# Conditioned mixing, gated state-space block and centroid-routed feed-forward layer

A Trainium2 kernel in raw Bass, and a series of changes to it. Each change is traced through the code, then its result is given.

Each engine has a `Queue` that records ops and waits in program order, and `emit` turns every event kind into one counting semaphore. `stage(n)` issues the ten projections of unit n on `pe`, their evacuation and SiLU on `act`, and the convolution taps on `dve`, interleaved with the last part of unit n - 1. Operands are split into a high and a low float32r part, so most products are three matmuls accumulated in one of the PSUM banks named `PP`, `PT`, `PG`, `PY` and `PO`. Small buffers such as `y`, `gmt`, `dtx` and `yss` have two slots chosen by `i % 2`, and waits on events of earlier tiles guard their reuse. After the stages, a loop over 16 token tiles runs the feed-forward layer and its centroid softmax.

## The inputs

The reference program's inputs, by name, type and shape:

~~~text
x: float32 [64, 32, 512]
cond_128: float32 [64, 128]
fside_S_0: float32 [32]
L0_cond_W0: float32 [128, 128]
L0_cond_b0: float32 [128]
L0_cond_W1: float32 [128, 128]
L0_cond_b1: float32 [128]
L0_cond_W2: float32 [128, 8]
L0_cond_b2: float32 [8]
L0_cond_weight: float32 [8, 32, 32, 1]
L0_cond_bias_k: float32 [8, 32]
L0_attn_in_proj_w: float32 [10304, 512]
L0_attn_conv_weight: float32 [6144, 4]
L0_attn_conv_bias: float32 [6144]
L0_attn_dt_bias: float32 [64]
L0_attn_A_log: float32 [64]
L0_attn_D: float32 [64]
L0_attn_norm_weight: float32 [4096]
L0_attn_out_proj_w: float32 [512, 4096]
L0_cond2_weight: float32 [32, 8, 9]
L0_cond2_c_weight: float32 [32, 128]
L0_ffn_weight: float32 [512, 512]
L0_ffn_bias: float32 [512]
L0_ffn_centroids: float32 [64, 512]
L0_ffn_assignments: int32 [512]
~~~

## The kernel

This version passes the check below. Parts that the changes do not touch are left out, as marked.

~~~python
from contextlib import ExitStack
import concourse.bass as bass
from concourse import mybir
from concourse.alu_op_type import AluOpType as ALU
F32 = mybir.dt.float32
FR = mybir.dt.float32r
I32 = mybir.dt.int32
ACT = mybir.ActivationFunctionType
AX = mybir.AxisListType
NT = 16
NS = 32
XP = 520
RW = 3
RO = 2
C_ID, C_U, C_GM, C_WM, C_ONE, C_R, C_V, C_B4, C_T16, C_IOTA, C_END = 0, 128, 256, 384, 512, 640, 768, 800, 804, 820, 821
P_CW, P_CB, P_D, P_NW, P_B0, P_B1, P_DTB, P_AL, P_END = 0, 192, 240, 272, 304, 305, 306, 307, 308
GELU_IN = 128 + 128 + 64 + 8
class Queue:
    def __init__(self, book, step=1):
        self.items, self.book = [], book
    def wait(self, kind, key):
        self.items.append(("wait", kind, key))
    def op(self, fn, kind=None, key=None, step=1):
        if kind is not None:
            events = self.book.setdefault(kind, {})
            assert key not in events, (kind, key)
            events[key] = (len(events) + 1) * step
        self.items.append(("op", fn, kind, step))
    def emit(self, eng, sems):
        seen = {}
        for it in self.items:
            if it[0] == "wait":
                v = self.book[it[1]][it[2]]
                if seen.get(it[1], 0) < v:
                    eng.wait_ge(sems[it[1]], v)
                    seen[it[1]] = v
            else:
                ins = it[1](eng)
                if it[2] is not None:
                    ins.then_inc(sems[it[2]], it[3])
def adaln_attn_ffn_kernel(nc, x, emb, gin, b2, wbank, biask, w_in, w_dt, w_out, prm, cst, cw2, ctxw, cbias,
                          w_ffn, b_ffn, asg, out):
    ctx = ExitStack()
    with ctx:
        def sb(name, shape, dt=F32):
            return ctx.enter_context(nc.sbuf_tensor(name, shape, dt))
# ... lines 47 to 85 left out
        C = sb("C", [128, C_END])
        P = sb("P", [128, P_END])
        AW = sb("AW", [128, NT, 32])
# ... lines 89 to 99 left out
        PS = ctx.enter_context(nc.psum_tensor("PS", [128, 8, 512], F32))
        PP, PT, PG, PY, PO = (0, 1), 2, 3, (4, 5), (6, 7)
# ... lines 102 to 105 left out
        def bc(a, *shape):
            return a.to_broadcast(list(shape))
# ... lines 108 to 119 left out
        def load_w(u, m):
            q = 10 * u + m
            if q >= RW:
                qq = q - RW
                sp.wait("w_lo", (qq // 10, qq % 10))
                sp.wait("w_hi", (qq // 10, qq % 10))
            sp.op(lambda e: e.dma_start(rw[:, q % RW, :], w_in[(10 * (u % 8) + m)]), f"ld_w{q % RW}", (u, m), 16)
        def load_o(u, j):
            q = 4 * u + j
            if q >= RO:
                qq = q - RO
                sp.wait("o_lo", (qq // 4, qq % 4))
                sp.wait("o_hi", (qq // 4, qq % 4))
            sp.op(lambda e: e.dma_start(ro[:, q % RO, :], w_out[4 * (u % 8) + j]), f"ld_o{q % RO}", (u, j), 16)
# ... lines 134 to 142 left out
        def split_w_hi(u, m):
            q = 10 * u + m
            act.wait(f"ld_w{q % RW}", (u, m))
            if u >= 1:
                act.wait("proj", (2 * u - 1, m))
            act.op(lambda e: e.copy(wh[:, m, :], rw[:, q % RW, :]), "w_hi", (u, m))
        def split_w_lo(u, m):
            q = 10 * u + m
            pool.wait("w_hi", (u, m))
            pool.op(lambda e: e.tensor_tensor(wl[:, m, :], rw[:, q % RW, :], f(wh[:, m, :]), ALU.subtract), "w_lo", (u, m))
        def split_o_hi(u, j):
            q, c = 4 * u + j, P_NW + 4 * (u % 8) + j
            act.wait(f"ld_o{q % RO}", (u, j))
            if u >= 1:
                act.wait("O", (2 * u - 1, 3))
            act.op(lambda e: e.mul(oh[:, j, :], ro[:, q % RO, :], P[:, c:c + 1]), "o_hi", (u, j))
        def split_o_lo(u, j):
            q, c = 4 * u + j, P_NW + 4 * (u % 8) + j
            dve.wait("o_hi", (u, j))
            dve.op(lambda e: e.scalar_tensor_tensor(out=ol[:, j, :], in0=ro[:, q % RO, :], scalar=P[:, c:c + 1],
                                                    in1=f(oh[:, j, :]), op0=ALU.mult, op1=ALU.subtract), "o_lo", (u, j))
        dve.op(lambda e: e.memset(acc[:, :, 0:4], 0.0), "pad", 0)
        dve.op(lambda e: e.memset(acc[:, :, 516:520], 0.0), "pad", 1)
        dve.op(lambda e: e.memset(scol[:, 0:1], 1.0), "sc", 0)
        dve.op(lambda e: e.memset(scol[:, 1:2], -3.0e38), "sc", 1)
        dve.wait("sc", 1)
        dve.op(lambda e: e.memset(scol[64:128, 1:2], -120.0), "sc", 2)
        dve.op(lambda e: e.memset(mh[:, :], -0.5), "sc", 3)
        dve.wait("ld_c", 0)
        dve.op(lambda e: e.tensor_copy(uf[:, :], C[:, C_U:C_U + 128]), "uf", 0)
        W0, W1, eT, W2 = gin_t[:, 0:128], gin_t[:, 128:256], gin_t[:, 256:320], gin_t[:, 320:328]
        h1, h2 = yg[:, 0:64], yg[:, 64:128]
        pe.wait("ld_g", 0)
        pe.op(lambda e: e.matmul(PS[:, PT, 0:64], W0, eT, start=True, stop=True), "mlp", 0)
        act.wait("mlp", 0)
        act.wait("ld_p", 0)
        act.op(lambda e: e.activation(h1, PS[:, PT, 0:64], ACT.Gelu, bias=P[:, P_B0:P_B0 + 1]), "mlpa", 0)
        pe.wait("mlpa", 0)
        pe.op(lambda e: e.matmul(PS[:, PG, 0:64], W1, h1, start=True, stop=True), "mlp", 1)
        act.wait("mlp", 1)
        act.op(lambda e: e.activation(h2, PS[:, PG, 0:64], ACT.Gelu, bias=P[:, P_B1:P_B1 + 1]), "mlpa", 1)
        pe.wait("mlpa", 1)
        pe.op(lambda e: e.matmul(PS[0:64, PT, 0:8], h2, W2, start=True, stop=True), "mlp", 2)
        dve.wait("mlp", 2)
        dve.wait("ld_b2", 0)
        lg, eb, att, nm1, sm1, rc1 = sm[:, 8:16], sm[:, 16:24], sm[:, 24:32], sm[:, 32:33], sm[:, 33:34], sm[:, 34:35]
        dve.op(lambda e: e.tensor_tensor(lg, PS[0:64, PT, 0:8], b2t, ALU.add), "sx", 0)
        dve.wait("sx", 0)
        dve.op(lambda e: e.tensor_reduce(nm1, lg, AX.X, ALU.max, negate=True), "sx", 1)
# ... lines 192 to 208 left out
        dve.wait("mix", 0)
        dve.op(lambda e: e.tensor_copy(big[:, 4096:4224], PS[:, PY[0], 0:128]), "mx", 0)
        dve.wait("mix", 1)
        dve.op(lambda e: e.tensor_copy(attT, PS[0:8, PY[1], 0:64]), "mx", 1)
        pe.wait("mx", 1)
        pe.op(lambda e: e.matmul(PS[0:64, PG, 64:96], attT, bkt, start=True, stop=True), "mix", 2)
        dve.wait("mix", 2)
        dve.op(lambda e: e.tensor_copy(agb[:, :], PS[0:64, PG, 64:96]), "mx", 2)
        dve.wait("ld_wb", 0)
        dve.wait("mx", 0)
        for c in range(4):
            tmp = big[:, 1024 * c:1024 * c + 1024].rearrange("p (t o k) -> p t o k", t=4, o=32)
# ... lines 221 to 229 left out
        dve.wait("rate", 0)
        dve.wait("sc", 3)
        dve.op(lambda e: e.tensor_scalar(scol[64:128, 0:1], s4[64:128, 1:2], -1.0, None, ALU.mult), "al", 1)
        act.wait("ld_wd", 0)
# ... lines 234 to 236 left out
        def X_dve(T):
            if T >= 1:
                dve.wait("X", T - 1)
            dve.wait("aw", T // 4)
            dve.op(lambda e: e.tensor_tensor(
                bd[:, :].rearrange("p (b o) -> p b o", b=4), bc(AW[:, T:T + 1, :], 128, 4, 32),
                bc(C[:, C_B4:C_B4 + 4].rearrange("p (b o) -> p b o", o=1), 128, 4, 32), ALU.mult), "bd", T)
            dve.wait("mx", 2)
            dve.op(lambda e: e.tensor_tensor(
                ab[:, :].rearrange("p (b o) -> p b o", b=4), bc(agb[:, :].rearrange("p (u o) -> p u o", u=1), 64, 4, 32),
                bc(C[0:64, C_ID + 4 * T:C_ID + 4 * T + 4].rearrange("p (b o) -> p b o", o=1), 64, 4, 32), ALU.mult), "ab", T)
        def X_pe(T, free):
            pe.wait("bd", T)
            pe.wait("ab", T)
            pe.wait(f"ld_x{T // 4}", 0)
            for w in free:
                pe.wait(*w)
            for k in range(4):
                pe.op(lambda e, k=k: e.matmul(PS[:, PT, 128 * k:128 * k + 128], acc[:, T, 4 + 128 * k:132 + 128 * k],
                                              bd[:, :], start=True, stop=False))
                fn = lambda e, k=k: e.matmul(PS[:, PT, 128 * k:128 * k + 128], C[0:64, C_ONE:C_ONE + 128], ab[:, :],
                                             start=False, stop=True)
                pe.op(fn, "X", T) if k == 3 else pe.op(fn)
        def X_split(T, dst_h=None):
            a = 128 * (T % 8)
            src = PS[:, PT, :].rearrange("p (k t) -> p k t", k=4)
            act.wait("X", T)
            act.op(lambda e: e.copy(xh[:, :, a:a + 128], src), "xh", T)
            dve.wait("xh", T)
            dve.op(lambda e: e.tensor_tensor(xl[:, :, a:a + 128], src, f(xh[:, :, a:a + 128]), ALU.subtract), "xl", T)
        def D_pe(b):
            a = 512 * (b % 2)
            pe.wait("wd", 0)
            pe.wait("wdl", 0)
            pe.wait("xl", 4 * b + 3)
            n = 0
            for k in range(4):
                for w, v in ((wdh, xh), (wdh, xl), (wdl, xh)):
                    fn = lambda e, k=k, w=w, v=v, n=n: e.matmul(PS[:, PT, :], w[:, 128 * k:128 * k + 128], v[:, k, a:a + 512],
                                                                start=(n == 0), stop=(n == 11))
                    pe.op(fn, "D", b) if n == 11 else pe.op(fn)
                    n += 1
        v0, v1, v2, v3 = (big[:, 6144 + 512 * i:6656 + 512 * i] for i in range(4))
        def D_chain(b, prev_y=None):
            st = [0]
            def step(fn):
                dve.op(fn, "dch", (b, st[0]))
                dve.wait("dch", (b, st[0]))
                st[0] += 1
            act.wait("D", b)
            if b >= 1:
                act.wait("DT", b - 1)
            if prev_y is not None:
                act.wait("Y", (prev_y, 3))
            act.op(lambda e: e.activation(v0, PS[:, PT, :], ACT.Identity, bias=P[:, P_DTB:P_DTB + 1]), "dv", b)
            dve.wait("dv", b)
            step(lambda e: e.scalar_tensor_tensor(out=v1, in0=v0, scalar=-1.0, in1=v0, op0=ALU.mult, op1=ALU.min))
# ... lines 294 to 306 left out
            dve.wait("al", 1)
            dve.op(lambda e: e.tensor_scalar(v1, v3, scol[:, 0:1], scol[:, 1:2], ALU.mult, ALU.max), "dsp", b)
        def DT_pe(b, free):
            pe.wait("dsp", b)
            pe.wait("dv", b)
            for w in free:
                pe.wait(*w)
            for i in range(4):
                fn = lambda e, i=i: e.transpose(PS[:, PT, 128 * i:128 * i + 128], v1[:, 128 * i:128 * i + 128], ident)
                pe.op(fn, "DT", b) if i == 3 else pe.op(fn)
        def DT_split(b):
            a = 4 * (b % 2)
            src = PS[:, PT, :].rearrange("p (i c) -> p i c", i=4)
            act.wait("DT", b)
            act.op(lambda e: e.copy(dtt[:, a:a + 4, :], src[:, :, 0:64]), "dtt", b)
            act.op(lambda e: e.copy(ah[:, a:a + 4, :], src[:, :, 64:128]), "ah", b)
            dve.wait("ah", b)
            dve.op(lambda e: e.tensor_tensor(al[:, a:a + 4, :], src[:, :, 64:128], f(ah[:, a:a + 4, :]), ALU.subtract), "alo", b)
        shared = [("mx", 2)]
        def who(n):
            return n // 16, (n % 16) // 2, n % 2
        def proj(n, m):
            half, g, tb = who(n)
            u, q, a = n // 2, 10 * n + m, 512 * (n % 2)
            pe.wait("w_hi", (u, m))
            pe.wait("w_lo", (u, m))
            pe.wait("xl", 4 * (2 * half + tb) + 3)
            if q >= 2:
                pe.wait("ev", divmod(q - 2, 10))
            bank = PP[q % 2]
            i = 0
            for k in range(4):
                for w, v in ((wh, xh), (wh, xl), (wl, xh)):
                    fn = lambda e, k=k, w=w, v=v, i=i: e.matmul(PS[:, bank, :], w[:, m, 128 * k:128 * k + 128],
                                                                v[:, k, a:a + 512], start=(i == 0), stop=(i == 11))
                    pe.op(fn, "proj", (n, m)) if i == 11 else pe.op(fn)
                    i += 1
        def evac(n, m):
# ... lines 345 to 348 left out
            if m < 6:
                z = 6 * n + m
                if z >= 2:
                    act.wait("tap", (*divmod(z - 2, 6), 2))
                    act.wait("silu", divmod(z - 2, 6))
                c = 6 * g + m
                if z == 0:
                    act.wait("mx", 1)
                    act.wait("aw", 3)
                    act.wait("mix", 2)
# ... lines 359 to 363 left out
            else:
                if n >= 1:
                    act.wait("yg", (n - 1, 3))
                act.op(lambda e: e.activation(gate[:, m - 6, :], PS[:, bank, :], ACT.Silu), "ev", (n, m))
        def taps(n, m):
            half, g, tb = who(n)
            z, c = 6 * n + m, 6 * g + m
            cv = cb[:, z % 2, :].rearrange("p (s t) -> p s t", t=32)
            pv = pb[:, z % 2, :].rearrange("p (s t) -> p s t", t=32)
            dve.wait("ev", (n, m))
            for i, d in enumerate((1, 2, 3)):
                w = P[:, P_CW + 4 * c + 3 - d:P_CW + 4 * c + 4 - d]
                dve.op(lambda e, d=d, w=w: e.scalar_tensor_tensor(out=cv[:, :, d:32], in0=pv[:, :, 0:32 - d], scalar=w,
                                                                  in1=cv[:, :, d:32], op0=ALU.mult, op1=ALU.add),
                       "tap", (n, m, i))
                if i < 2:
                    dve.wait("tap", (n, m, i))
        def silu(n, m):
            z = 6 * n + m
            act.wait("tap", (n, m, 2))
            if m < 2:
                if n >= 1:
                    act.wait("G", (n - 1, 3))
                dst = (Bs, Cs)[m]
            else:
                if n >= 1:
                    act.wait("T", (n - 1, 3))
                    act.wait("xsd", (n - 1, 3))
                dst = xs[:, m - 2, :]
            act.op(lambda e: e.activation(dst, cb[:, z % 2, :], ACT.Silu), "silu", (n, m))
        def xsd_op(n, j):
            half, g, tb = who(n)
            act.wait("silu", (n, 2 + j))
            if n >= 1:
                act.wait("y", (n - 1, 3))
            c = P_D + 4 * g + j
            act.op(lambda e: e.mul(xsd[:, j, :], xs[:, j, :], P[:, c:c + 1]), "xsd", (n, j))
        def av(n):
            half, g, tb = who(n)
            b = 2 * half + tb
            pool.wait("dtt", b)
            pool.wait("ah", b)
            pool.wait("alo", b)
            if n >= 1:
                pool.wait("O", (n - 1, 3))
            for src, dst, kind in ((ah, avh, "avh"), (al, avl, "avl")):
                pool.op(lambda e, src=src, dst=dst: e.tensor_tensor(
                    dst.rearrange("p (i h t) -> p i h t", i=4, h=8),
                    bc(f(src[:, 4 * tb:4 * tb + 4, 8 * g:8 * g + 8]).rearrange("p i (h o) -> p i h o", o=1), 128, 4, 8, 32),
                    bc(C[:, C_V:C_V + 32].rearrange("p (a b t) -> p a b t", a=1, b=1), 128, 4, 8, 32), ALU.mult), kind, n)
        def seg(n):
            pe.wait("avh", n)
            pe.wait("avl", n)
            pe.wait("uf", 0)
            for r in range(2):
                if n >= 1:
                    pe.wait("acc", (n - 1, 2 + r))
                pe.op(lambda e, r=r: e.matmul(PS[:, PO[r], :], uf[:, :], avh[:, 512 * r:512 * r + 512], start=True, stop=False))
                pe.op(lambda e, r=r: e.matmul(PS[:, PO[r], :], uf[:, :], avl[:, 512 * r:512 * r + 512], start=False, stop=True),
                      "seg", (n, r))
        def expo(n):
            for r in range(2):
                act.wait("seg", (n, r))
                if n >= 1:
                    act.wait("M", (n - 1, 3))
                act.op(lambda e, r=r: e.activation(Lt[:, 512 * r:512 * r + 512], PS[:, PO[r], :], ACT.Exp), "L", (n, r))
        def A(n, i):
            z, a = 4 * n + i, 128 * i
            if i == 0 and n in block_at:
                pe.wait("ah", block_at[n])
                pe.wait("alo", block_at[n])
            for m in range(6):
                pe.wait("silu", (n, m))
            if z >= 1:
                pe.wait("dtx", divmod(z - 1, 4))
            for j in range(4):
                fn = lambda e, j=j: e.transpose(PS[:, PT, 128 * j:128 * j + 128], xs[:, j, a:a + 128], ident)
                pe.op(fn, "T", (n, i)) if j == 3 else pe.op(fn)
            pe.wait(*shared[0])
            shared[0] = ("Gm", (n, i))
            pe.op(lambda e: e.matmul(PS[:, PG, 128 * (i % 2):128 * (i % 2) + 128], Bs[:, a:a + 128], Cs[:, a:a + 128],
                                     start=True, stop=True), "G", (n, i))
        def A_dve(n, i):
            half, g, tb = who(n)
            z, r = 4 * n + i, i % 2
            dve.wait("T", (n, i))
            dve.wait("dtt", 2 * half + tb)
            if z >= 2:
                dve.wait("Y", divmod(z - 2, 4))
            dve.op(lambda e: e.tensor_tensor(
                dtx[:, r, :].rearrange("p (h c) -> p h c", h=8), PS[:, PT, :].rearrange("p (h c) -> p h c", h=8),
                bc(dtt[:, 4 * tb + i, 8 * g:8 * g + 8].rearrange("p (h o) -> p h o", o=1), 128, 8, 64), ALU.mult), "dtx", (n, i))
            dve.wait("G", (n, i))
            if z >= 2:
                dve.wait("M", divmod(z - 2, 4))
            dve.op(lambda e: e.tensor_tensor(gmt[:, r, :], PS[:, PG, 128 * r:128 * r + 128], C[:, C_GM:C_GM + 128], ALU.mult),
                   "Gm", (n, i))
            dve.wait("L", (n, i // 2))
            if i == 0 and n in block_at:
                dve.wait("DT", block_at[n])
            dve.wait("Gm", (n, i))
            dve.op(lambda e: e.tensor_tensor(
                Mb[:, r], bc(Lt[:, 256 * i:256 * i + 256].rearrange("p (h o t) -> p h o t", h=8, o=1), 128, 8, 4, 32),
                bc(gmt[:, r, :].rearrange("p (o q t) -> p o q t", o=1, q=4), 128, 8, 4, 32), ALU.mult), "M", (n, i))
        def Y(n, i):
            z, r = 4 * n + i, i % 2
            pe.wait("M", (n, i))
            pe.wait("dtx", (n, i))
            if z >= 2:
                pe.wait("y", divmod(z - 2, 4))
            for h in range(8):
                c = 64 * (h % 2)
                fn = lambda e, h=h, c=c: e.matmul(PS[c:c + 64, PY[r], 128 * (h // 2):128 * (h // 2) + 128],
                                                  dtx[:, r, 64 * h:64 * h + 64], Mb[:, r, h], start=True, stop=True)
                pe.op(fn, "Y", (n, i)) if h == 7 else pe.op(fn)
        def y_dve(n, i):
            z, r, a = 4 * n + i, i % 2, 128 * i
            dve.wait("Y", (n, i))
            for j in range(4):
                dve.wait("xsd", (n, j))
            if z >= 2:
                dve.wait("yq", divmod(z - 2, 4))
                dve.wait("yg", divmod(z - 2, 4))
            dve.op(lambda e: e.tensor_tensor(y[:, r, :].rearrange("p (j t) -> p j t", j=4),
                                             PS[:, PY[r], :].rearrange("p (j t) -> p j t", j=4),
                                             xsd[:, :, a:a + 128], ALU.add), "y", (n, i))
            dve.wait("y", (n, i))
            for m in range(6, 10):
                dve.wait("ev", (n, m))
            if z >= 1:
                dve.wait("yl", divmod(z - 1, 4))
            dve.op(lambda e: e.tensor_tensor(yg[:, :].rearrange("p (j t) -> p j t", j=4),
                                             y[:, r, :].rearrange("p (j t) -> p j t", j=4),
                                             gate[:, :, a:a + 128], ALU.mult), "yg", (n, i))
        def y_act(n, i):
            z, r = 4 * n + i, i % 2
            act.wait("y", (n, i))
            if z >= 1:
                act.wait("ys1", divmod(z - 1, 4))
            act.op(lambda e: e.activation(yq[:, :], y[:, r, :], ACT.Square), "yq", (n, i))
            act.wait("yg", (n, i))
            act.wait("seg", (n, 1))
            if z >= 2:
                act.wait("O", divmod(z - 2, 4))
            act.op(lambda e: e.copy(yh[:, r, :], yg[:, :]), "yh", (n, i))
        def y_pool(n, i):
            z, r = 4 * n + i, i % 2
            pool.wait("yq", (n, i))
            if z >= 1:
                pool.wait("ys2", divmod(z - 1, 4))
            pool.op(lambda e: e.tensor_tensor(ysum[:, :], yq[:, 0:256], yq[:, 256:512], ALU.add), "ys1", (n, i))
            pool.wait("ys1", (n, i))
            if z >= 2:
                pool.wait("S", divmod(z - 2, 4))
            pool.op(lambda e: e.tensor_tensor(yss[:, r, :], ysum[:, 0:128], ysum[:, 128:256], ALU.add), "ys2", (n, i))
            pool.wait("yh", (n, i))
            pool.op(lambda e: e.tensor_tensor(yl[:, r, :], yg[:, :], f(yh[:, r, :]), ALU.subtract), "yl", (n, i))
        def S(n, i):
            z, r = 4 * n + i, i % 2
            pe.wait("ys2", (n, i))
            pe.wait(*shared[0])
            shared[0] = ("var", (n, i))
            pe.op(lambda e: e.matmul(PS[:, PG, 256 + 128 * r:384 + 128 * r], yss[:, r, :], C[:, C_ONE:C_ONE + 128],
                                     start=True, stop=True), "S", (n, i))
        def rstd_dve(n, i):
            z, r = 4 * n + i, i % 2
            dve.wait("S", (n, i))
            if z >= 4:
                dve.wait("rs", divmod(z - 4, 4))
            dve.op(lambda e: e.tensor_scalar(vr[:, i:i + 1], PS[:, PG, 256 + 128 * r:257 + 128 * r], 1.0 / 512.0, 1e-5,
                                             ALU.mult, ALU.add), "var", (n, i))
        def rstd_pool(n, i):
            z = 4 * n + i
            pool.wait("var", (n, i))
            pool.wait("sc", 3)
            if z >= 4:
                pool.wait("acc", divmod(z - 4, 4))
            pool.op(lambda e: e.tensor_tensor(rs[:, i:i + 1], vr[:, i:i + 1], mh[:, 0:1], ALU.pow), "rs", (n, i))
        def O(n, i):
            z, r, u = 4 * n + i, i % 2, n // 2
            pe.wait("yh", (n, i))
            pe.wait("yl", (n, i))
            pe.wait("o_lo", (u, 3))
            if i < 2:
                pe.wait("L", (n, i))
            if z >= 2:
                pe.wait("acc", divmod(z - 2, 4))
            q = 0
            for j in range(4):
                for v, w in ((yh, oh), (yh, ol), (yl, oh)):
                    fn = lambda e, j=j, v=v, w=w, q=q: e.matmul(PS[:, PO[r], :], v[:, r, 128 * j:128 * j + 128], w[:, j, :],
                                                                start=(q == 0), stop=(q == 11))
                    pe.op(fn, "O", (n, i)) if q == 11 else pe.op(fn)
                    q += 1
        def add_out(n, i):
            half, g, tb = who(n)
            T, r = 8 * half + 4 * tb + i, i % 2
            dve.wait("O", (n, i))
            dve.wait("rs", (n, i))
            dve.wait("X", T)
            if n >= 2 and g >= 1:
                dve.wait("acc", (n - 2, i))
            dve.op(lambda e: e.scalar_tensor_tensor(out=acc[:, T, 4:516], in0=PS[:, PO[r], :], scalar=rs[:, i:i + 1],
                                                    in1=acc[:, T, 4:516], op0=ALU.mult, op1=ALU.add), "acc", (n, i))
        for m in range(10):
# ... lines 569 to 577 left out
        DT_split(0)
        block_at = {0: 1, 15: 2, 16: 3}
        def X_tile(T, n):
            free = [("xl", T - 1)]
            if n == 0:
                free += [("alo", 0), ("ah", 0)]
            else:
                free.append(("dtx", (n - 1, 3)))
            X_dve(T)
            X_pe(T, free)
            X_split(T)
        def stage(n):
            real, prev = n < NS, n >= 1
            b = block_at.get(n)
            for m in range(10 if real else 7):
                if prev:
                    if m == 0:
                        y_dve(n - 1, 0)
                        y_act(n - 1, 0)
                        y_pool(n - 1, 0)
                        A_dve(n - 1, 3)
                        y_dve(n - 1, 1)
                        y_act(n - 1, 1)
                        y_pool(n - 1, 1)
                    if m == 1:
                        y_dve(n - 1, 2)
                    if m == 2:
                        y_act(n - 1, 2)
                        y_pool(n - 1, 2)
                        y_dve(n - 1, 3)
                    if m == 3:
                        y_act(n - 1, 3)
                        y_pool(n - 1, 3)
                    if 2 <= m <= 5:
                        rstd_dve(n - 1, m - 2)
                        rstd_pool(n - 1, m - 2)
                        add_out(n - 1, m - 2)
                if real:
                    if m == 7:
                        A_dve(n, 0)
                    if m == 8:
                        A_dve(n, 1)
                    if m == 9:
                        A_dve(n, 2)
                    if m == 6:
                        av(n)
                if b is not None and m <= 1:
                    X_tile(4 * b + 2 * m, n)
                if real:
                    proj(n, m)
                    evac(n, m)
                    if m < 6:
                        taps(n, m)
                    if 1 <= m <= 6:
                        silu(n, m - 1)
                    if m == 6:
                        xsd_op(n, 0)
                        xsd_op(n, 1)
                    if m in (7, 8):
                        xsd_op(n, m - 5)
                    if n % 2 == 0 and m >= 6:
                        split_o_hi(n // 2, m - 6)
                        split_o_lo(n // 2, m - 6)
                    if n % 2 == 1 and n < NS - 1:
                        split_w_hi(n // 2 + 1, m)
                        split_w_lo(n // 2 + 1, m)
                if b is not None:
                    if m <= 1:
                        X_tile(4 * b + 2 * m + 1, n)
                    if m == 2:
                        D_pe(b)
                        D_chain(b, n - 1 if prev else None)
                if prev:
                    if m == 0:
                        Y(n - 1, 2)
                    if m == 1:
                        Y(n - 1, 3)
                    if 1 <= m <= 4:
                        S(n - 1, m - 1)
                        O(n - 1, m - 1)
                if real:
                    if m == 6:
                        if b is not None:
                            DT_pe(b, [])
                            DT_split(b)
                        A(n, 0)
                    if m == 7:
                        seg(n)
                        expo(n)
# ... lines 667 to 677 left out
        sp.wait("y", (end_n, 3))
        sp.wait("yg", (end_n, 3))
        sp.wait("Y", (end_n, 3))
        sp.op(lambda e: e.dma_start(cwr, cw2), "ld_cw", 0, 16)
# ... lines 682 to 695 left out
        act.op(lambda e: e.copy(fh, raw), "fh", 0)
        pool.wait("fh", 0)
        pool.op(lambda e: e.tensor_tensor(fl, raw, f(fh), ALU.subtract), "fl", 0)
        dve.wait("ld_cw", 0)
        dve.wait("w_lo", (15, 9))
# ... lines 701 to 703 left out
        pe.wait("ld_cx", 0)
        pe.wait("alo", 3)
        pe.wait("dtx", (end_n, 3))
        pe.op(lambda e: e.matmul(PS[0:64, PT, 0:32], fin[:, 32:96], fin[:, 0:32], start=True, stop=True), "cx", 0)
# ... lines 708 to 750 left out
        def x3_ops(T):
# ... lines 752 to 758 left out
            if T >= 2:
                dve.wait("x3l", T - 2)
            dve.op(lambda e: e.tensor_tensor(x3v, src, bc(cxr[T // 4][:, 128 * (T % 4):128 * (T % 4) + 128].rearrange("p (o t) -> p o t", o=1),
                                                          128, 4, 128), ALU.add), "x3", T)
            act.wait("x3", T)
            if T >= 8:
                act.wait("ff", T - 8)
            act.op(lambda e: e.copy(xh[:, :, a:a + 128], x3v), "x3h", T)
            pool.wait("x3h", T)
            pool.op(lambda e: e.tensor_tensor(xl[:, :, a:a + 128], x3v, f(xh[:, :, a:a + 128]), ALU.subtract), "x3l", T)
        def ffn(T):
            a, r = 128 * (T % 8), T % 2
            banks = (PY, PO)[r]
            pe.wait("x3l", T)
            pe.wait("fl", 0)
            if T >= 2:
                pe.wait("dn", (T - 2, 1))
                pe.wait("se", T - 2)
            else:
                pe.wait("y" if T == 0 else "acc", (end_n, 3))
            for c in range(2):
                q = 0
                for k in range(4):
                    for v, w in ((xh, fh), (xh, fl), (xl, fh)):
                        fn = lambda e, k=k, v=v, w=w, q=q, c=c: e.matmul(PS[:, banks[c], 0:288], v[:, k, a:a + 128],
                                                                         w[:, k, 288 * c:288 * c + 288],
                                                                         start=(q == 0), stop=(q == 11))
                        pe.op(fn, "ff", T) if (q == 11 and c == 1) else pe.op(fn)
                        q += 1
        def ffn_ops(T):
            r = T % 2
            banks = (PY, PO)[r]
            lgt = PS[:, banks[1], 224:288]
            nm, sx, rc = s4[:, 2 + r:3 + r], s4[:, 4 + r:5 + r], s4[:, 6 + r:7 + r]
            d = spots[T]
            dve.wait("ff", T)
            if T >= 1:
                dve.wait("fn", T - 1)
                dve.wait("q", T - 1)
            dve.op(lambda e: e.tensor_reduce(s4[:, 0:1], lgt, AX.X, ALU.max), "fm", T)
            dve.wait("fm", T)
            dve.op(lambda e: e.tensor_scalar(nm, s4[:, 0:1], -10.0, None, ALU.mult), "fn", T)
            act.wait("fn", T)
            if T >= 2:
                act.wait("pm", T - 2)
                act.wait("qm", T - 2)
            act.op(lambda e: e.activation(ex[:, r, :], lgt, ACT.Exp, bias=nm, scale=10.0, accum_out=sx), "se", T)
            dve.wait("ld_bf", 0)
            if T == 0:
                dve.wait("fl", 0)
                dve.wait("cr", 3)
                dve.wait("w2c", 0)
                dve.wait("oh0", 0)
                dve.wait("Y", (end_n, 3))
            dve.op(lambda e: e.tensor_tensor(d[:, 0:288], PS[:, banks[0], 0:288], bB[:, 0:288], ALU.add), "dn", (T, 0))
            dve.wait("se", T)
            dve.op(lambda e: e.tensor_tensor(d[:, 288:512], PS[:, banks[1], 0:224], bB[:, 288:512], ALU.add), "dn", (T, 1))
            dve.wait("se", T)
            dve.op(lambda e: e.reciprocal(rc, sx), "frc", T)
            dve.wait("frc", T)
            dve.op(lambda e: e.tensor_scalar(ex[:, r, :], ex[:, r, :], rc, None, ALU.mult), "pp", T)
            dve.wait("pp", T)
            dve.wait("pm", T - 1)
            dve.op(lambda e: e.tensor_tensor(pmx[:, :], pmx[:, :], ex[:, r, :], ALU.max), "pm", T)
            dve.op(lambda e: e.tensor_reduce(s4[:, 1:2], ex[:, r, :], AX.X, ALU.max), "qm", T)
            dve.wait("qm", T)
            dve.op(lambda e: e.tensor_scalar(qs[:, T:T + 1], s4[:, 1:2], 0.01, None, ALU.is_gt), "q", T)
        for T in range(NT + 1):
# ... lines 827 to 829 left out
            if T >= 1:
                ffn(T - 1)
                ffn_ops(T - 1)
        pe.wait("pm", NT - 1)
        pe.wait("cxr", 3)
        pe.op(lambda e: e.transpose(PS[0:64, PT, 0:128], pmx[:, :], ident), "pt", 0)
        dve.wait("pt", 0)
        csel = gmt[0:64, 0, 0:128]
        dve.op(lambda e: e.tensor_reduce(sm[:, 40:41], PS[0:64, PT, 0:128], AX.X, ALU.max), "cs", 0)
        dve.wait("cs", 0)
        dve.op(lambda e: e.tensor_scalar(csel, bc(sm[:, 40:41], 64, 128), 0.01, None, ALU.is_gt), "cs", 1)
        pe.wait("cs", 1)
        pe.wait("oh1", 0)
        pe.wait("var", (end_n, 3))
        pe.op(lambda e: e.matmul(PS[:, PG, :], csel, ohf, start=True, stop=True), "rsel", 0)
        rowm = yg[:, :]
        dve.wait("rsel", 0)
        dve.op(lambda e: e.tensor_copy(rowm, PS[:, PG, :]), "rm", 0)
        dve.wait("rm", 0)
        pool.wait("rm", 0)
        pool.wait("dn", (NT - 1, 1))
        for T in range(NT):
            d = spots[T]
            eng, k = (pool, "mp") if T % 3 == 2 else (dve, "md")
            if eng is dve:
                dve.wait("dn", (T, 1))
# ... lines 856 to 865 left out
        sems = {k: ctx.enter_context(nc.semaphore("s_" + k)) for k in book}
# ... lines 867 to 872 left out
def kernel(x, cond_128, fside_S_0, L0_cond_W0, L0_cond_b0, L0_cond_W1, L0_cond_b1, L0_cond_W2, L0_cond_b2,
# ... lines 874 to 879 left out
    A = np.asarray
# ... lines 881 to 884 left out
    b2 = np.tile(A(L0_cond_b2)[None, :], (64, 1))
    wbank = np.tile(A(L0_cond_weight)[..., 0].transpose(2, 1, 0).reshape(32, 256), (4, 1))
    wi = A(L0_attn_in_proj_w)
    def lay(rows):
        return wi[rows].T.reshape(4, 128, 128).transpose(1, 0, 2).reshape(128, 512)
# ... lines 890 to 903 left out
    dtb = np.tile(A(L0_attn_dt_bias), 2)[:, None]
    alog = np.tile(A(L0_attn_A_log), 2)[:, None]
# ... lines 906 to 923 left out
    cw2 = np.tile(np.tile(w2.transpose(1, 2, 0), (4, 1, 1)), (4, 1, 4)).reshape(128, 9 * 128)
    ctxw = cat([A(L0_cond2_c_weight).T, embT], axis=1)
    cbias = np.tile(A(fside_S_0)[None, :], (64, 1))
    w_ffn = cat([A(L0_ffn_weight).T, A(L0_ffn_centroids).T], axis=1).reshape(4, 128, 576).transpose(1, 0, 2)
    b_ffn = np.tile(cat([A(L0_ffn_bias), np.zeros(64, np.float32)])[None, :], (128, 1))
    asg = np.tile(A(L0_ffn_assignments)[None, :], (64, 1))
# ... lines 930 to 933 left out
    for name, a in arrays.items():
        a = np.ascontiguousarray(a)
        maps[f"in_{name}"] = a
        args.append(nc.dram_tensor(f"in_{name}", a.shape, mybir.dt.from_np(a.dtype), kind="ExternalInput").ap())
    o = nc.dram_tensor("out_x", (16, 128, 512), F32, kind="ExternalOutput").ap()
# ... lines 939 to 942 left out
~~~

## The check

Each version is built for the chip and then run in the instruction-level simulator with its race detector on. The run must end, and the outputs must be finite and agree with the reference within bounds. A version can fail by a data race (a PSUM bank conflict among them), a semaphore race, a deadlock, NaN or inf, wrong values, a read of memory that it has not written, or a refusal by the build. The simulator fills memory that was never written with NaN and refuses most reads of bytes that still belong to an earlier tile.

## Change 1, to the kernel above

~~~diff
--- before.py
+++ after.py
@@ -388,7 +388,6 @@
             else:
                 if n >= 1:
                     act.wait("T", (n - 1, 3))
-                    act.wait("xsd", (n - 1, 3))
                 dst = xs[:, m - 2, :]
             act.op(lambda e: e.activation(dst, cb[:, z % 2, :], ACT.Silu), "silu", (n, m))
         def xsd_op(n, j):
@@ -483,7 +482,6 @@
                 dve.wait("xsd", (n, j))
             if z >= 2:
                 dve.wait("yq", divmod(z - 2, 4))
-                dve.wait("yg", divmod(z - 2, 4))
             dve.op(lambda e: e.tensor_tensor(y[:, r, :].rearrange("p (j t) -> p j t", j=4),
                                              PS[:, PY[r], :].rearrange("p (j t) -> p j t", j=4),
                                              xsd[:, :, a:a + 128], ALU.add), "y", (n, i))
@@ -792,9 +790,6 @@
             nm, sx, rc = s4[:, 2 + r:3 + r], s4[:, 4 + r:5 + r], s4[:, 6 + r:7 + r]
             d = spots[T]
             dve.wait("ff", T)
-            if T >= 1:
-                dve.wait("fn", T - 1)
-                dve.wait("q", T - 1)
             dve.op(lambda e: e.tensor_reduce(s4[:, 0:1], lgt, AX.X, ALU.max), "fm", T)
             dve.wait("fm", T)
             dve.op(lambda e: e.tensor_scalar(nm, s4[:, 0:1], -10.0, None, ALU.mult), "fn", T)
~~~

The change removes the "xsd" wait in `silu`, the "yg" wait before the "y" add in `y_dve`, and the "fn" and "q" waits at the head of `ffn_ops`. Two things are to be checked: whether "yg" has finished reading a slot of `y` before "y" rewrites it two tiles later, and whether "fn" and "q" have finished reading the `s4` columns before the next "fm" and "qm" rewrite them.

`y` has two slots, `r = i % 2`, so "y" of tile z rewrites what "yg" of tile z - 2 reads. The `y_dve` call for tile z - 1 comes earlier on `dve`, and its "yl" wait names tile z - 2. `y_pool` issues that "yl" after `pool.wait("yh", (n, i))`, and `y_act` issues that "yh" after `act.wait("yg", (n, i))`. So "yg" of tile z - 2 has finished before `dve` reaches "y" of tile z.

"fm" T rewrites `s4[:, 0:1]`, read by "fn" T - 1. "se" T - 1 waited for that "fn", and `dve` waited for "se" T - 1 in the previous call. "qm" T rewrites `s4[:, 1:2]`, read by "q" T - 1. Ahead of "qm" T stands `dve.wait("frc", T)`, on an instruction issued behind that "q". The Trainium skill (PSUM — Partial Sum Buffer) states that VectorE's queue is strict FIFO, so "q" is covered.

For `xs`, "y" (n - 1, 0) waits for all four "xsd", and `y_act(n - 1, 0)` waits for it ahead of `silu(n, 2)`.

Verdict: it passes the check.

Result: the version passed the check.

## Change 2, on top of change 1

~~~diff
--- before.py
+++ after.py
@@ -165,7 +165,6 @@
         dve.op(lambda e: e.memset(acc[:, :, 516:520], 0.0), "pad", 1)
         dve.op(lambda e: e.memset(scol[:, 0:1], 1.0), "sc", 0)
         dve.op(lambda e: e.memset(scol[:, 1:2], -3.0e38), "sc", 1)
-        dve.wait("sc", 1)
         dve.op(lambda e: e.memset(scol[64:128, 1:2], -120.0), "sc", 2)
         dve.op(lambda e: e.memset(mh[:, :], -0.5), "sc", 3)
         dve.wait("ld_c", 0)
@@ -322,7 +321,6 @@
             act.op(lambda e: e.copy(ah[:, a:a + 4, :], src[:, :, 64:128]), "ah", b)
             dve.wait("ah", b)
             dve.op(lambda e: e.tensor_tensor(al[:, a:a + 4, :], src[:, :, 64:128], f(ah[:, a:a + 4, :]), ALU.subtract), "alo", b)
-        shared = [("mx", 2)]
         def who(n):
             return n // 16, (n % 16) // 2, n % 2
         def proj(n, m):
@@ -435,11 +433,11 @@
                 pe.wait("silu", (n, m))
             if z >= 1:
                 pe.wait("dtx", divmod(z - 1, 4))
+            if z >= 2:
+                pe.wait("Gm", divmod(z - 2, 4))
             for j in range(4):
                 fn = lambda e, j=j: e.transpose(PS[:, PT, 128 * j:128 * j + 128], xs[:, j, a:a + 128], ident)
                 pe.op(fn, "T", (n, i)) if j == 3 else pe.op(fn)
-            pe.wait(*shared[0])
-            shared[0] = ("Gm", (n, i))
             pe.op(lambda e: e.matmul(PS[:, PG, 128 * (i % 2):128 * (i % 2) + 128], Bs[:, a:a + 128], Cs[:, a:a + 128],
                                      start=True, stop=True), "G", (n, i))
         def A_dve(n, i):
@@ -453,8 +451,6 @@
                 dtx[:, r, :].rearrange("p (h c) -> p h c", h=8), PS[:, PT, :].rearrange("p (h c) -> p h c", h=8),
                 bc(dtt[:, 4 * tb + i, 8 * g:8 * g + 8].rearrange("p (h o) -> p h o", o=1), 128, 8, 64), ALU.mult), "dtx", (n, i))
             dve.wait("G", (n, i))
-            if z >= 2:
-                dve.wait("M", divmod(z - 2, 4))
             dve.op(lambda e: e.tensor_tensor(gmt[:, r, :], PS[:, PG, 128 * r:128 * r + 128], C[:, C_GM:C_GM + 128], ALU.mult),
                    "Gm", (n, i))
             dve.wait("L", (n, i // 2))
@@ -507,8 +503,6 @@
         def y_pool(n, i):
             z, r = 4 * n + i, i % 2
             pool.wait("yq", (n, i))
-            if z >= 1:
-                pool.wait("ys2", divmod(z - 1, 4))
             pool.op(lambda e: e.tensor_tensor(ysum[:, :], yq[:, 0:256], yq[:, 256:512], ALU.add), "ys1", (n, i))
             pool.wait("ys1", (n, i))
             if z >= 2:
@@ -519,8 +513,8 @@
         def S(n, i):
             z, r = 4 * n + i, i % 2
             pe.wait("ys2", (n, i))
-            pe.wait(*shared[0])
-            shared[0] = ("var", (n, i))
+            if z >= 2:
+                pe.wait("var", divmod(z - 2, 4))
             pe.op(lambda e: e.matmul(PS[:, PG, 256 + 128 * r:384 + 128 * r], yss[:, r, :], C[:, C_ONE:C_ONE + 128],
                                      start=True, stop=True), "S", (n, i))
         def rstd_dve(n, i):
@@ -590,26 +584,16 @@
             for m in range(10 if real else 7):
                 if prev:
                     if m == 0:
-                        y_dve(n - 1, 0)
-                        y_act(n - 1, 0)
-                        y_pool(n - 1, 0)
                         A_dve(n - 1, 3)
-                        y_dve(n - 1, 1)
-                        y_act(n - 1, 1)
-                        y_pool(n - 1, 1)
-                    if m == 1:
-                        y_dve(n - 1, 2)
-                    if m == 2:
-                        y_act(n - 1, 2)
-                        y_pool(n - 1, 2)
-                        y_dve(n - 1, 3)
-                    if m == 3:
-                        y_act(n - 1, 3)
-                        y_pool(n - 1, 3)
+                    if m in (0, 1, 2):
+                        y_dve(n - 1, m + 1)
+                        y_act(n - 1, m + 1)
+                        y_pool(n - 1, m + 1)
                     if 2 <= m <= 5:
                         rstd_dve(n - 1, m - 2)
                         rstd_pool(n - 1, m - 2)
-                        add_out(n - 1, m - 2)
+                    if 3 <= m <= 6:
+                        add_out(n - 1, m - 3)
                 if real:
                     if m == 7:
                         A_dve(n, 0)
@@ -617,6 +601,9 @@
                         A_dve(n, 1)
                     if m == 9:
                         A_dve(n, 2)
+                        y_dve(n, 0)
+                        y_act(n, 0)
+                        y_pool(n, 0)
                     if m == 6:
                         av(n)
                 if b is not None and m <= 1:
@@ -628,11 +615,8 @@
                         taps(n, m)
                     if 1 <= m <= 6:
                         silu(n, m - 1)
-                    if m == 6:
-                        xsd_op(n, 0)
-                        xsd_op(n, 1)
-                    if m in (7, 8):
-                        xsd_op(n, m - 5)
+                    if m >= 6:
+                        xsd_op(n, m - 6)
                     if n % 2 == 0 and m >= 6:
                         split_o_hi(n // 2, m - 6)
                         split_o_lo(n // 2, m - 6)
@@ -652,7 +636,8 @@
                         Y(n - 1, 3)
                     if 1 <= m <= 4:
                         S(n - 1, m - 1)
-                        O(n - 1, m - 1)
+                    if 2 <= m <= 5:
+                        O(n - 1, m - 2)
                 if real:
                     if m == 6:
                         if b is not None:
@@ -795,8 +780,7 @@
             dve.op(lambda e: e.tensor_scalar(nm, s4[:, 0:1], -10.0, None, ALU.mult), "fn", T)
             act.wait("fn", T)
             if T >= 2:
-                act.wait("pm", T - 2)
-                act.wait("qm", T - 2)
+                act.wait("pp", T - 2)
             act.op(lambda e: e.activation(ex[:, r, :], lgt, ACT.Exp, bias=nm, scale=10.0, accum_out=sx), "se", T)
             dve.wait("ld_bf", 0)
             if T == 0:
@@ -806,7 +790,6 @@
                 dve.wait("oh0", 0)
                 dve.wait("Y", (end_n, 3))
             dve.op(lambda e: e.tensor_tensor(d[:, 0:288], PS[:, banks[0], 0:288], bB[:, 0:288], ALU.add), "dn", (T, 0))
-            dve.wait("se", T)
             dve.op(lambda e: e.tensor_tensor(d[:, 288:512], PS[:, banks[1], 0:224], bB[:, 288:512], ALU.add), "dn", (T, 1))
             dve.wait("se", T)
             dve.op(lambda e: e.reciprocal(rc, sx), "frc", T)
~~~

The change replaces the `shared` chain on bank `PG` with per-slot waits, drops several other waits, and reschedules `y_dve`, `y_act`, `y_pool`, `xsd_op`, `O` and `add_out` within `stage`. Two things are to be checked: whether matmuls into `PG` stay ordered against reads of that bank, and whether everything `y_act(n, 0)` waits for at `m == 9` can be signalled without work queued behind it on `act`.

In `PG` the slots of `G` are columns 0 to 255 and those of `S` 256 to 511, and each slot waits for its own reader two tiles back, so the bytes are ordered. The bank is not: `S(n, 1)` follows `S(n, 0)` on `pe` and no longer waits for "var" (n, 0), so its write can meet that read, a bank collision on a chip.

At `m == 9`, `y_act(n, 0)` precedes `xsd_op(n, 3)` on `act`. It waits for "y" (n, 0), which `dve` holds behind "xsd" (n, 3). `act` and `dve` wait for each other in stage 0.

The prologue comes before any stage. There the fourth printed memset fills `scol[:, 1:2]` on 128 partitions and the fifth rewrites `scol[64:128, 1:2]`. With `dve.wait("sc", 1)` gone, no semaphore orders these two writes of 64 partitions: a data race. The Trainium skill (VectorE: DVE Perf Modes) models the fifth as held, its output starting in quadrant 2 after one in quadrant 0, so here only the check's rule is broken.

Verdict: it fails with a data race.

Result: the version failed with a data race.

~~~text
RaceCondition: Single-core race (core 0)
WRITE(scol) without proper synchronization with prior op WRITE(scol) which is DVE instruction #4, but this WRITE is only synchronized with DVE instructions through #0.
Prior Instruction I-14637 : DVE Memset out=[dt.float32@scol_set+1:[[2, 128], [1, 1]]] mode=Const constant=4284592614  update:S[s_sc]++1
Current Instruction I-14638 : DVE Memset out=[dt.float32@scol_set+129:[[2, 64], [1, 1]]] mode=Const constant=3270508544  update:S[s_sc]++1
~~~

## Change 3, to the kernel above

~~~diff
--- before.py
+++ after.py
@@ -481,6 +481,10 @@
             dve.wait("Y", (n, i))
             for j in range(4):
                 dve.wait("xsd", (n, j))
+            if n in block_at and i == 0:
+                dve.wait("DT", block_at[n])
+            if z == 0:
+                dve.wait("DT", 0)
             if z >= 2:
                 dve.wait("yq", divmod(z - 2, 4))
                 dve.wait("yg", divmod(z - 2, 4))
@@ -498,6 +502,8 @@
         def y_act(n, i):
             z, r = 4 * n + i, i % 2
             act.wait("y", (n, i))
+            if n in block_at and i == 0:
+                act.wait("dsp", block_at[n])
             if z >= 1:
                 act.wait("ys1", divmod(z - 1, 4))
             act.op(lambda e: e.activation(yq[:, :], y[:, r, :], ACT.Square), "yq", (n, i))
~~~

The change adds waits on "DT" before the "y" add in `y_dve`, for tile 0 and for the first tile of each stage in `block_at`, and a wait on "dsp" in `y_act`. Two things are to be checked: whether `pe` can reach each awaited "DT" without needing the "y" that now waits for it, and whether each awaited "dsp" can be signalled without work queued behind `y_act` on `act`.

`A_dve(n, 0)`, queued on `dve` at `m == 7` of stage n, already has `dve.wait("DT", block_at[n])` in front of "M" (n, 0). `y_dve(n, 0)` is queued in stage n + 1. `emit` issues a wait only when `seen.get(it[1], 0) < v`, so the repeated targets 2, 3 and 4 add no instruction. "DT" 0 is lower still: `D_chain(1)` waits for it before "dv" 1, and `DT_pe(1)` waits for "dv" 1. Nor is the order new. "y" (n, 0) waits for "Y" (n, 0), that matmul group waits for "M" (n, 0), and "M" waits for "DT", so `pe` reaches "DT" without this "y".

In `y_act(n, 0)` the "dsp" wait follows `act.wait("y", (n, i))`. By the same chain that "y" comes after "DT" of the block, and `DT_pe` opens with `pe.wait("dsp", b)`. "dsp" therefore has its count when "y" arrives, and the new wait passes at once. The "dv" from which it starts is queued on `act` at `m == 2` of stage n, one stage ahead of `y_act(n, 0)`.

Verdict: it passes the check.

Result: the version passed the check.
